# A change to a kernel

A Trainium2 kernel in Tile for eight cores. Each change is traced through the code before it is run; then its result is given, and at the end why.

## The inputs

From the reference program:

~~~python
kernel_name = 'mk_sandwich_d1_jaxref_r4_e679bc'
_drawn_inputs = setup_float32
def setup_float32(seed: int=0):
    np.random.seed(seed)
    _w = jnp.asarray
    def _L0_attn_setup():
        import jax, jax.numpy as jnp
        import numpy as np
        HIDDEN = 512
        N_HEADS = 16
        HEAD_DIM = HIDDEN // N_HEADS
        BATCH = 2
        SEQ = 512
        key = jax.random.key(0)
        ks = jax.random.split(key, 9)
        std = HIDDEN ** (-0.5)
        inp = {'hidden_states': jax.random.normal(ks[0], (BATCH, SEQ, HIDDEN), dtype=jnp.float32), 'q_w': jax.random.normal(ks[1], (HIDDEN, HIDDEN), dtype=jnp.float32) * std, 'k_w': jax.random.normal(ks[2], (HIDDEN, HIDDEN), dtype=jnp.float32) * std, 'v_w': jax.random.normal(ks[3], (HIDDEN, HIDDEN), dtype=jnp.float32) * std, 'o_w': jax.random.normal(ks[4], (HIDDEN, HIDDEN), dtype=jnp.float32) * std, 'q_b': jnp.zeros((HIDDEN,), dtype=jnp.float32), 'k_b': jnp.zeros((HIDDEN,), dtype=jnp.float32), 'v_b': jnp.zeros((HIDDEN,), dtype=jnp.float32), 'o_b': jnp.zeros((HIDDEN,), dtype=jnp.float32)}
        return inp
    _L0_attn_in = _L0_attn_setup()
    def _L0_ffn_setup():
        import jax, jax.numpy as jnp
        import numpy as np
        HIDDEN = 512
        INTER = 2048
        BATCH, LOCAL_SEQ = (2, 1024)
        key = jax.random.key(0)
        k1, k2, k3 = jax.random.split(key, 3)
        h_shard = jax.random.normal(k1, (BATCH, LOCAL_SEQ, HIDDEN), dtype=jnp.float32)
        w_gate_up = jax.random.normal(k2, (2 * INTER, HIDDEN), dtype=jnp.float32) * 0.02
        w_down = jax.random.normal(k3, (HIDDEN, INTER), dtype=jnp.float32) * 0.02
        return {'h_shard': h_shard, 'w_gate_up': w_gate_up, 'w_down': w_down}
    _L0_ffn_in = _L0_ffn_setup()
    _d = {'L0_attn_hidden_states': _L0_attn_in['hidden_states'], 'L0_attn_q_w': _L0_attn_in['q_w'], 'L0_attn_k_w': _L0_attn_in['k_w'], 'L0_attn_v_w': _L0_attn_in['v_w'], 'L0_attn_o_w': _L0_attn_in['o_w'], 'L0_attn_q_b': _L0_attn_in['q_b'], 'L0_attn_k_b': _L0_attn_in['k_b'], 'L0_attn_v_b': _L0_attn_in['v_b'], 'L0_attn_o_b': _L0_attn_in['o_b'], 'L0_ffn_w_gate_up': _L0_ffn_in['w_gate_up'], 'L0_ffn_w_down': _L0_ffn_in['w_down']}
    _x0 = _d['L0_attn_hidden_states']
    _d['L0_attn_hidden_states'] = jax.random.normal(jax.random.fold_in(jax.random.key(0), 1), (2, 1024, 512), dtype=_x0.dtype)
    del _x0
    return _d
def setup_float32(seed=0):
    import zlib
    import numpy as np
    out = dict(_drawn_inputs(seed))
    spreads = {'L0_attn_q_b': (0.0, 0.1),
     'L0_attn_k_b': (0.0, 0.1),
     'L0_attn_v_b': (0.0, 0.1),
     'L0_attn_o_b': (0.0, 0.1)}
    factors = {}
    for name, (base, spread) in spreads.items():
        noise = np.random.default_rng([zlib.crc32(name.encode()), seed]).standard_normal(out[name].shape)
        drawn = base * np.exp(spread * noise) if base else spread * noise
        out[name] = jnp.asarray(drawn.astype(out[name].dtype))
    for name, factor in factors.items():
        out[name] = (out[name] * factor).astype(out[name].dtype)
    return out
def setup_inputs():
    return {k: jnp.asarray(v).astype(jnp.bfloat16) for k, v in setup_float32(0).items()}
~~~

## The kernel

This version passes the check below.

~~~python
from concourse import mybir, bass
from concourse.libnrt import PhysicalAddress, get_dma_mask_from_physical, logical_to_physical_core_id
ET = mybir.EngineType
ALU = mybir.AluOpType
AF = mybir.ActivationFunctionType
BF = mybir.dt.bfloat16
F32 = mybir.dt.float32
EPS = 1e-5
SCALE = 1.0 / (32.0 ** 0.5)
GROUPS = [list(range(8))]
def input_shard_spec():
    r8 = ("core_a", "core_b", "hbm")
    j4 = ("core_b", "hbm")
    return {
        "L0_attn_hidden_states": ("core_a", None, None),
        "L0_attn_q_w": (j4, None),
        "L0_attn_k_w": (j4, None),
        "L0_attn_v_w": (j4, None),
        "L0_attn_q_b": (j4,),
        "L0_attn_k_b": (j4,),
        "L0_attn_v_b": (j4,),
        "L0_attn_o_w": (r8, None),
        "L0_ffn_w_gate_up": (r8, None),
        "L0_ffn_w_down": (None, r8),
    }
def peer_of(arm, rank):
    base = arm.logical - arm.logical % 8
    ph = logical_to_physical_core_id(base + rank, node_id_4=arm.node_id_4, trn_type="TRN2")
    return ph, PhysicalAddress.from_phys(ph)
def kernel(tc, ins, outs):
    nc = tc.nc
    x_in = ins["L0_attn_hidden_states"]
    out = outs[0]
    with (
        tc.sbuf_pool(name="const", bufs=1) as cp,
        tc.sbuf_pool(name="work", bufs=2) as wp,
        tc.sbuf_pool(name="pp", bufs=12) as ppool,
        tc.psum_pool(name="big", bufs=2) as big,
        tc.psum_pool(name="acc", bufs=1) as accp,
        tc.manual_schedule(),
    ):
        xt = cp.tile([128, 8, 512], BF, name="xt")
        xown = cp.tile([128, 2, 512], BF, name="xown")
        wq_raw = cp.tile([128, 3, 512], BF, name="wq_raw")
        o_raw = cp.tile([64, 512], BF, name="o_raw")
        gu_raw = cp.tile([128, 4, 512], BF, name="gu_raw")
        d_raw = cp.tile([128, 4, 256], BF, name="d_raw")
        qb = cp.tile([128, 1], BF, name="qb")
        kb = cp.tile([128, 1], BF, name="kb")
        qb32 = cp.tile([128, 1], F32, name="qb32")
        kb32 = cp.tile([128, 1], F32, name="kb32")
        vb = cp.tile([128, 128], BF, name="vb")
        ob = cp.tile([1, 512], BF, name="ob")
        ident = cp.tile([128, 128], BF, name="ident")
        trim = cp.tile([128, 128], BF, name="trim")
        ones = cp.tile([128, 128], BF, name="ones")
        onesj = cp.tile([128, 4, 32], BF, name="onesj")
        sel = cp.tile([128, 4, 4, 32], BF, name="sel")
        mhalf = cp.tile([128, 4], F32, name="mhalf")
        wqkvT = cp.tile([128, 3, 4, 128], BF, name="wqkvT")
        wa_snd = cp.tile([128, 256 + 1024], BF, name="wa_snd")
        wa = cp.tile([128, 8, 256 + 1024], BF, name="wa")
        wb_snd = cp.tile([128, 1024], BF, name="wb_snd")
        wbf = cp.tile([128, 8, 1024], BF, name="wbf")
        d_snd = cp.tile([128, 1024], BF, name="d_snd")
        wdf = cp.tile([128, 8, 1024], BF, name="wdf")
        o_snd = wa_snd[:, :256].rearrange("p (h c) -> p h c", h=4)
        wo = wa[:, :, :256].rearrange("p r (h c) -> p r h c", h=4)
        wgu = [w.rearrange("p r (q h c) -> p q r h c", q=2, h=4) for w in (wa[:, :, 256:], wbf[:])]
        wd = wdf[:].rearrange("p r (b h) -> p r b h", b=2)
        xnT = [cp.tile([128, 4, 4, 128], BF, name=f"xnT{t}") for t in range(2)]
        qT = [cp.tile([128, 512], BF, name=f"qT{t}") for t in range(2)]
        kT = [cp.tile([128, 512], BF, name=f"kT{t}") for t in range(2)]
        vv = [cp.tile([128, 4, 128], BF, name=f"vv{t}") for t in range(2)]
        at_snd = [cp.tile([128, 4, 128], BF, name=f"at_snd{t}") for t in range(2)]
        at_rcv = [cp.tile([128, 4, 128], BF, name=f"at_rcv{t}") for t in range(2)]
        fin = [[cp.tile([128, 256], BF, name=f"fin{t}{c}") for c in range(2)] for t in range(2)]
        fall = [[[cp.tile([128, 4, 256], BF, name=f"fall{t}{c}{b}") for b in range(2)] for c in range(2)] for t in range(2)]
        xv = x_in[0].rearrange("(n p) f -> p n f", p=128)
        guv = ins["L0_ffn_w_gate_up"].rearrange("(a p) h -> p a h", p=128)
        for n in range(4):
            nc.sync.dma_start(out=xt[:, n], in_=xv[:, n])
        for n in (0, 1):
            nc.sync.dma_start(out=wq_raw[:, n, :], in_=ins[f"L0_attn_{'qkv'[n]}_w"][:, :])
        nc.sync.dma_start(out=gu_raw[:, 0:2], in_=guv[:, 0:2])
        nc.sync.dma_start(out=o_raw[:], in_=ins["L0_attn_o_w"][:, :])
        nc.sync.dma_start(out=qb[:], in_=ins["L0_attn_q_b"].rearrange("(p o) -> p o", o=1))
        nc.sync.dma_start(out=kb[:], in_=ins["L0_attn_k_b"].rearrange("(p o) -> p o", o=1))
        nc.sync.dma_start(out=wq_raw[:, 2, :], in_=ins["L0_attn_v_w"][:, :])
        for n in (4, 6):
            nc.sync.dma_start(out=xt[:, n : n + 2], in_=xv[:, n : n + 2])
        nc.sync.dma_start(out=vb[:], in_=ins["L0_attn_v_b"].rearrange("(o f) -> o f", o=1).to_broadcast([128, 128]))
        nc.sync.dma_start(out=gu_raw[:, 2:4], in_=guv[:, 2:4])
        nc.sync.dma_start(out=d_raw[:], in_=ins["L0_ffn_w_down"].rearrange("(a p) i -> p a i", p=128))
        nc.sync.dma_start(out=ob[:], in_=ins["L0_attn_o_b"].rearrange("(o f) -> o f", o=1))
        pid = nc.sync.partition_id()
        xo = x_in[0].rearrange("(t k p) f -> k p t f", t=2, k=4, p=128)
        nc.sync.dma_start(out=xown[:], in_=xo[bass.ds(pid % 4, 1)].rearrange("k p t f -> p (k t) f"))
        nc.vector.memset(ones[:], 1.0)
        nc.vector.memset(mhalf[:], -0.5)
        nc.scalar.preload_act_table_set("exp_and_others")
        nc.gpsimd.memset(ident[:], 0.0)
        nc.gpsimd.affine_select(out=ident[:], in_=ident[:], compare_op=ALU.not_equal, fill=1.0, base=0, pattern=[[-1, 128]], channel_multiplier=1)
        nc.gpsimd.memset(trim[:], 1.0)
        nc.gpsimd.affine_select(out=trim[:], in_=trim[:], compare_op=ALU.is_ge, fill=0.0, base=0, pattern=[[1, 128]], channel_multiplier=-1)
        nc.gpsimd.memset(sel[:], 0.0)
        nc.gpsimd.affine_select(out=sel[:], in_=sel[:], compare_op=ALU.not_equal, fill=1.0, base=0, pattern=[[-1, 4], [-32, 4], [0, 32]], channel_multiplier=1)
        nc.gpsimd.memset(onesj[:], 0.0)
        for j in range(4):
            nc.gpsimd.memset(onesj[:].rearrange("p j (a b) -> p j a b", b=4)[:, j, :, j], 1.0)
        def warm_up(tile, n):
            for _ in range(n):
                nc.tensor.matmul(tile, ones[:], ones[:].unsqueeze(1).to_broadcast([128, 4, 128]), start=True, stop=True)
        def stats(src, tag):
            st = wp.tile([128, 6], F32, name=f"st_{tag}")
            mv = wp.tile([128, 2], F32, name=f"mv_{tag}")
            rs = wp.tile([128, 1], F32, name=f"rs_{tag}")
            ve = wp.tile([128, 1], F32, name=f"ve_{tag}")
            nc.vector.bn_stats(st[:], src)
            nc.vector.bn_aggr(mv[:], st[:])
            nc.vector.tensor_scalar(ve[:], mv[:, 1:2], EPS, None, ALU.add)
            nc.gpsimd.tensor_tensor(rs[:], ve[:], mhalf[:, 0:1], ALU.pow)
            return mv, rs
        def transposes(srcs, width, tag="big"):
            pt = (big if tag == "big" else accp).tile([128, 8, 128], BF, name="pt", tag=tag)
            for i, s in enumerate(srcs):
                nc.tensor.transpose(pt[:, i, :width], s, ident[: s.shape[0], : s.shape[0]])
            return pt[:, : len(srcs), :width]
        def exchange_attention(cc, t, sem):
            for arm in tc.SwitchCoreId([ET.Pool], n=128):
                r = arm.logical % 8
                tr = []
                for k in range(4):
                    _, pa = peer_of(arm, r // 4 * 4 + k)
                    tr.append(bass.RemoteDMATransfer(
                        dma_engine_mask=0xF << (4 * k), srcs=[at_snd[t][:, k]],
                        dsts=[bass.Dst(at_rcv[t][:, r % 4], rid=pa.rid, pnc=pa.pnc, write_sem=sem.sem)]))
                cc.remote_dma_fused(tr)
            cc.wait_inc(sem, 16, acquire=[at_rcv[t][:]])
        def to_rank0(cc, t, sems):
            for arm in tc.SwitchCoreId([ET.Pool], n=128):
                r = arm.logical % 8
                ph, pa = peer_of(arm, 0)
                mask = get_dma_mask_from_physical(int(arm) % 128, ph)
                for c in range(2):
                    sem = sems[(2 * (r // 4) + c) % len(sems)].sem
                    cc.remote_dma_fused([bass.RemoteDMATransfer(
                        dma_engine_mask=mask, srcs=[fin[t][c][:]],
                        dsts=[bass.Dst(fall[t][c][r // 4][:, r % 4], rid=pa.rid, pnc=pa.pnc, write_sem=sem)])])
                if r == 0:
                    n = [sum(get_dma_mask_from_physical(peer_of(arm, 4 * b + k)[0], ph).bit_count() for k in range(4)) for b in range(2)]
                    if len(sems) == 1:
                        cc.wait_inc(sems[0], 2 * sum(n), acquire=[f[:] for fc in fall[t] for f in fc])
                    else:
                        for b in range(2):
                            for c in range(2):
                                cc.wait_inc(sems[2 * b + c], n[b], acquire=[fall[t][c][b][:]])
        st0 = cp.tile([128, 8, 6], F32, name="st0")
        mv0 = cp.tile([128, 8, 2], F32, name="mv0")
        ve0 = cp.tile([128, 8], F32, name="ve0")
        rs0 = cp.tile([128, 8], F32, name="rs0")
        junk = cp.tile([128, 512], BF, name="junk")
        sums = cp.tile([128, 2, 2], F32, name="sums")
        msq = cp.tile([128, 2], F32, name="msq")
        xns = cp.tile([128, 8, 512], BF, name="xns")
        with tc.collective(replica_groups=GROUPS, shared_outs=[t[:] for t in (wa, wbf, wdf, *at_rcv, *fall[0][0], *fall[0][1])], sems=6) as cc:
            s_wa, s_at0, s_wb, s_wd, s_at1, s_out = cc.sems
            wt = big.tile([128, 512], F32, name="wt", tag="big")
            warm_up(wt[:], 11)
            def ln0_sums(t):
                n = 4 * t + 3
                nc.scalar.activation(junk[:], xt[:, n, :], AF.Identity, accum_out=sums[:, 0, t : t + 1])
                nc.scalar.activation(junk[:], xt[:, n, :], AF.Square, accum_out=sums[:, 1, t : t + 1])
            def ln0_stats(n):
                nc.vector.bn_stats(st0[:, n, :], xt[:, n, :])
                nc.vector.bn_aggr(mv0[:, n, :], st0[:, n, :])
            def ln0_eps(a, b):
                nc.vector.tensor_scalar(ve0[:, a:b], mv0[:, a:b, 1], EPS, None, ALU.add)
            def ln0_small(t):
                n = 4 * t + 3
                nc.vector.tensor_scalar(mv0[:, n, 0:1], sums[:, 0, t : t + 1], 1.0 / 512, None, ALU.mult)
                nc.vector.tensor_tensor(msq[:, t : t + 1], mv0[:, n, 0:1], mv0[:, n, 0:1], ALU.mult)
                nc.vector.tensor_scalar(ve0[:, n : n + 1], sums[:, 1, t : t + 1], 1.0 / 512, EPS, ALU.mult, ALU.add)
                nc.vector.tensor_tensor(ve0[:, n : n + 1], ve0[:, n : n + 1], msq[:, t : t + 1], ALU.subtract)
            def ln0_pow(a, b):
                nc.gpsimd.tensor_tensor(rs0[:, a:b], ve0[:, a:b], mhalf[:, : b - a], ALU.pow)
            def ln0_apply(n):
                nc.vector.tensor_scalar(xns[:, n, :], xt[:, n, :], mv0[:, n, 0:1], rs0[:, n : n + 1], ALU.subtract, ALU.mult)
            def ln0_turn(n, tag, copy):
                pt = transposes([xns[:, n + j, 128 * i : 128 * i + 128] for j in range(2) for i in range(4)], 128, tag)
                copy(xnT[n // 4][:, n % 4 : n % 4 + 2].rearrange("p j h f -> p (j h) f"), pt)
            def attn_weight(i, tag, copy):
                copy(wqkvT[:, i], transposes([wq_raw[:, i, 128 * h : 128 * h + 128] for h in range(4)], 128, tag))
            def gate_up_weight(g, tag, copy):
                pt = transposes([gu_raw[:, 2 * g + q, 128 * h : 128 * h + 128] for q in range(2) for h in range(4)], 128, tag)
                copy((wb_snd[:] if g else wa_snd[:, 256:]).rearrange("p (q c) -> p q c", c=128), pt)
            def down_weight(tag):
                pt = transposes([d_raw[:, a, 128 * b : 128 * b + 128] for b in range(2) for a in range(4)], 128, tag)
                nc.vector.tensor_copy(d_snd[:].rearrange("p (a f) -> p a f", f=128), pt)
            pqs = {}
            def proj(i, t, tag, engine, hs=range(4)):
                if 0 in hs:
                    pqs[i, t] = accp.tile([128, 512], F32, name=f"pq{i}", tag=tag)
                pq = pqs[i, t]
                for h in hs:
                    nc.tensor.matmul(pq[:], wqkvT[:, i, h, :], xnT[t][:, :, h, :], start=h == 0, stop=h == 3)
                if 3 not in hs:
                    return
                dst, bias = ((qT, qb32), (kT, kb32))[i]
                if engine is nc.scalar:
                    nc.scalar.activation(dst[t][:], pq[:], AF.Identity, bias=bias[:])
                else:
                    nc.vector.tensor_scalar(dst[t][:], pq[:], bias[:], None, ALU.add)
            pvs = {}
            def val(t, js):
                if 0 in js:
                    pvs[t] = accp.tile([128, 4, 128], F32, name="pv", tag=("po1", "ps0")[t])
                for j in js:
                    for h in range(4):
                        nc.tensor.matmul(pvs[t][:, j, :], xnT[t][:, j, h, :], wqkvT[:, 2, h, :], start=h == 0, stop=h == 3)
            def val_out(t):
                nc.vector.tensor_tensor(vv[t][:], pvs[t][:], vb[:].unsqueeze(1).to_broadcast([128, 4, 128]), ALU.add)
            steps = [(0, kts) for kts in ([0], [1], [2, 3])] + [(1, kts) for kts in ([0], [1], [2], [3], [4], [5], [6, 7])]
            accs = {}
            probs = {}
            def spans(step):
                t, kts = steps[step]
                at = 0
                for kt in kts:
                    j0 = max(0, kt - 4 * t)
                    w = 512 - 128 * j0
                    yield kt, j0, at, w
                    at += w
            def score(step, pr):
                t, kts = steps[step]
                sc = big.tile([128, 2, 512], F32, name="sc", tag="big")
                for kt, j0, at, w in spans(step):
                    for hh in range(2):
                        h = 2 * pr + hh
                        nc.tensor.matmul(sc[:, hh, at : at + w], kT[kt // 4][32 * h : 32 * h + 32, 128 * (kt % 4) : 128 * (kt % 4) + 128],
                                         qT[t][32 * h : 32 * h + 32, 128 * j0 :], start=True, stop=True)
                pt = ppool.tile([128, 2, 512], BF, name="P")
                nc.scalar.activation(pt[:, :, : at + w], sc[:, :, : at + w], AF.Exp, scale=SCALE)
                probs[step, pr] = pt
            def masks(step):
                t, kts = steps[step]
                for pr in range(2):
                    for kt, j0, at, w in spans(step):
                        if kt >= 4 * t:
                            p = probs[step, pr][:, :, at : at + 128]
                            if t:
                                nc.vector.tensor_tensor(p, p, trim[:].unsqueeze(1).to_broadcast([128, 2, 128]), ALU.mult)
                            else:
                                nc.gpsimd.affine_select(out=p, in_=p, compare_op=ALU.is_ge, fill=0.0, base=0, pattern=[[0, 2], [1, 128]], channel_multiplier=-1)
            def values(step):
                t, kts = steps[step]
                if kts[0] == 0:
                    accs[t] = (accp.tile([128, 512], F32, name="po", tag=f"po{t}"), accp.tile([128, 128], F32, name="ps", tag=f"ps{t}"))
                po, ps = accs[t]
                for kt, j0, at, w in spans(step):
                    for h in range(4):
                        nc.tensor.matmul(po[32 * h : 32 * h + 32, 128 * j0 :], vv[kt // 4][:, kt % 4, 32 * h : 32 * h + 32], probs[step, h // 2][:, h % 2, at : at + w],
                                         start=kt == 0, stop=kt == 4 * t + 3)
            def row_sums(step):
                t, kts = steps[step]
                po, ps = accs[t]
                for kt, j0, at, w in spans(step):
                    for j in range(j0, 4):
                        for h in range(4):
                            nc.tensor.matmul(ps[32 * h : 32 * h + 32, :], onesj[:, j, :], probs[step, h // 2][:, h % 2, at + 128 * (j - j0) : at + 128 * (j - j0) + 128],
                                             start=kt == 0 and j == 0, stop=kt == 4 * t + 3 and j == 3)
            def attend(step, *between):
                for pr in range(2):
                    score(step, pr)
                    for call in between[pr] if pr < len(between) else ():
                        call()
                if step < 3:
                    masks(step)
            def do(f, *args):
                return lambda: f(*args)
            recs = {}
            def invert(t):
                po, ps = accs[t]
                rec = wp.tile([128, 128], BF, name="rec")
                pc = wp.tile([128, 512], F32, name="pc")
                nc.scalar.copy(pc[:], po[:])
                with nc.allow_low_precision("probabilities are bf16"):
                    nc.vector.reciprocal(rec[:], ps[:])
                recs[t] = rec, pc
            def normalize(t):
                rec, pc = recs[t]
                rb = accp.tile([128, 4, 128], F32, name="rb", tag=f"ps{t}")
                for j in range(4):
                    nc.tensor.matmul(rb[:, j, :], sel[:, j].rearrange("p h d -> p (h d)"), rec[:], start=True, stop=True)
                nc.vector.tensor_tensor(at_snd[t][:].rearrange("p j f -> p (j f)"), pc[:], rb[:].rearrange("p j f -> p (j f)"), ALU.mult)
            mvx = cp.tile([128, 2, 2], F32, name="mvx")
            vxe = cp.tile([128, 2], F32, name="vxe")
            def own_stats():
                for t in range(2):
                    st = wp.tile([128, 6], F32, name="st_x")
                    nc.vector.bn_stats(st[:], xown[:, t, :])
                    nc.vector.bn_aggr(mvx[:, t, :], st[:])
                nc.vector.tensor_scalar(vxe[:], mvx[:, :, 1], EPS, None, ALU.add)
            def post_steps(t):
                po = accp.tile([128, 512], F32, name="pop", tag=f"po{t}")
                nc.tensor.matmul(po[:], ones[0:1, :], ob[:], start=True, stop=False)
                yield
                for k in range(4):
                    nc.tensor.matmul(po[:], at_rcv[t][:, k, :], wo[:, :, k, :], start=False, stop=k == 3)
                mv1, rs1 = stats(po[:], "b")
                cj = wp.tile([128, 512], F32, name="cj")
                cov = wp.tile([128, 1], F32, name="cov")
                nc.vector.scalar_tensor_tensor(cj[:], po[:], mv1[:, 0:1], xown[:, t, :], ALU.subtract, ALU.mult, accum_out=cov[:])
                nc.vector.tensor_scalar(cov[:], cov[:], 2.0 / 512, None, ALU.mult)
                yield
                ve = wp.tile([128, 1], F32, name="ve_c")
                rs2 = wp.tile([128, 1], F32, name="rs_c")
                nc.vector.scalar_tensor_tensor(ve[:], mv1[:, 1:2], rs1[:], cov[:], ALU.mult, ALU.add)
                nc.vector.scalar_tensor_tensor(ve[:], ve[:], rs1[:], vxe[:, t : t + 1], ALU.mult, ALU.add)
                nc.gpsimd.tensor_tensor(rs2[:], ve[:], mhalf[:, 0:1], ALU.pow)
                xr = wp.tile([128, 512], F32, name="xr")
                nc.vector.scalar_tensor_tensor(xr[:], po[:], rs1[:], xown[:, t, :], ALU.mult, ALU.add)
                c1 = wp.tile([128, 1], F32, name="c1")
                m2 = wp.tile([128, 1], F32, name="m2")
                nc.vector.tensor_tensor(c1[:], mv1[:, 0:1], rs1[:], ALU.mult)
                nc.vector.tensor_tensor(m2[:], c1[:], mvx[:, t, 0:1], ALU.add)
                yield
                xn = wp.tile([128, 512], BF, name="xn2")
                nc.vector.tensor_scalar(xn[:], xr[:], m2[:], rs2[:], ALU.subtract, ALU.mult)
                yield
                xn2T = wp.tile([128, 4, 128], BF, name="xn2T")
                pt = transposes([xn[:, 128 * i : 128 * i + 128] for i in range(4)], 128, f"po{t}")
                nc.vector.tensor_copy(xn2T[:], pt)
                x1 = wp.tile([128, 512], F32, name="x1")
                nc.gpsimd.tensor_scalar(x1[:], xr[:], c1[:], None, ALU.subtract)
                yield x1, xn2T
            acts = {}
            def gate_up(t, xn2T, p, tags=None, mid=()):
                if p == 0:
                    acts[t] = wp.tile([128, 4, 4, 128], BF, name="act")
                if tags:
                    gu = [accp.tile([128, 4, 128], F32, name=f"pg{u}", tag=tag)[:] for u, tag in enumerate(tags)]
                else:
                    pg = big.tile([128, 2, 4, 128], F32, name="pg", tag="big")
                    gu = [pg[:, u] for u in range(2)]
                for u in range(2):
                    for rr in range(4):
                        for h in range(4):
                            nc.tensor.matmul(gu[u][:, rr, :], wgu[p // 2][:, p % 2, 4 * u + rr, h, :], xn2T[:, h, :], start=h == 0, stop=h == 3)
                    if u == 0:
                        for call in mid:
                            call()
                sg = wp.tile([128, 4, 128], F32, name="sg")
                nc.scalar.activation(sg[:], gu[0], AF.Tanh, scale=0.5)
                hg = wp.tile([128, 4, 128], F32, name="hg")
                nc.vector.scalar_tensor_tensor(hg[:], sg[:], 1.0, gu[0], ALU.add, ALU.mult)
                nc.vector.scalar_tensor_tensor(acts[t][:, p], hg[:], 0.5, gu[1], ALU.mult, ALU.mult)
            def down(t, x1, between=lambda p: None):
                act = acts[t]
                pd = [accp.tile([128, 256], F32, name=f"pd{c}", tag=f"{n}{t}") for c, n in enumerate(("po", "ps"))]
                st = wp.tile([128, 2, 6], F32, name="st_d")
                for i, (ps_, c) in enumerate((((0, 1, 2), 0), ((0, 1, 2), 1), ((3,), 0), ((3,), 1))):
                    for p in ps_:
                        for rr in range(4):
                            it = 4 * rr + p
                            nc.tensor.matmul(pd[c][:], act[:, p, rr, :], wd[:, it // 2, it % 2, 256 * c : 256 * c + 256], start=p + rr == 0, stop=p + rr == 6)
                    if ps_ == (3,):
                        nc.vector.bn_stats(st[:, c, :], pd[c][:])
                    between(i)
                mv = wp.tile([128, 2], F32, name="mv_d")
                rs = wp.tile([128, 1], F32, name="rs_d")
                ve = wp.tile([128, 1], F32, name="ve_d")
                nc.vector.bn_aggr(mv[:], st[:].rearrange("p c s -> p (c s)"))
                nc.vector.tensor_scalar(ve[:], mv[:, 1:2], EPS, None, ALU.add)
                nc.gpsimd.tensor_tensor(rs[:], ve[:], mhalf[:, 0:1], ALU.pow)
                y = wp.tile([128, 2, 256], F32, name="y")
                for c in range(2):
                    nc.vector.tensor_scalar(y[:, c, :], pd[c][:], mv[:, 0:1], None, ALU.subtract)
                for c in range(2):
                    nc.vector.scalar_tensor_tensor(fin[t][c][:], y[:, c, :], rs[:], x1[:, 256 * c : 256 * c + 256], ALU.mult, ALU.add)
            def fill(tag, n):
                warm_up(accp.tile([128, 512], F32, name="fill", tag=tag)[:], n)
            ln0_stats(0)
            ln0_stats(1)
            ln0_eps(0, 2)
            ln0_pow(0, 2)
            ln0_sums(0)
            attn_weight(0, "po0", nc.scalar.copy)
            attn_weight(1, "ps0", nc.scalar.copy)
            gate_up_weight(0, "po1", nc.scalar.copy)
            ln0_stats(2)
            ln0_eps(2, 3)
            ln0_small(0)
            ln0_pow(2, 4)
            ln0_apply(0)
            ln0_apply(1)
            ln0_turn(0, "big", nc.scalar.copy)
            ln0_apply(2)
            ln0_apply(3)
            nc.vector.tensor_copy(o_snd, transposes([o_raw[:, 128 * h : 128 * h + 128] for h in range(4)], 64, "ps1"))
            cc.remote_dma_broadcast_einops(wa[:], wa_snd[:], remote_sem=s_wa, repeat="R p f -> S p R f")
            cc.wait_inc(s_wa, 16, acquire=[wa[:]])
            ln0_turn(2, "big", nc.vector.tensor_copy)
            nc.vector.tensor_copy(qb32[:], qb[:])
            nc.vector.tensor_copy(kb32[:], kb[:])
            attn_weight(2, "ps1", nc.vector.tensor_copy)
            ln0_sums(1)
            proj(0, 0, "po0", nc.scalar)
            proj(1, 0, "ps0", nc.scalar)
            ln0_stats(4)
            ln0_stats(5)
            ln0_eps(4, 6)
            ln0_pow(4, 6)
            ln0_stats(6)
            ln0_eps(6, 7)
            ln0_small(1)
            ln0_pow(6, 8)
            val(0, (0, 1, 2))
            for n in range(4, 8):
                ln0_apply(n)
            attend(0, [do(val, 0, (3,))], [do(fill, "ps1", 1), do(ln0_turn, 4, "ps0", nc.vector.tensor_copy)])
            attend(1, [], [do(ln0_turn, 6, "po0", nc.vector.tensor_copy), do(fill, "ps1", 1)])
            val_out(0)
            attend(2, [], [do(proj, 0, 1, "ps1", nc.vector)])
            own_stats()
            values(0)
            row_sums(0)
            attend(3, [do(values, 1), do(row_sums, 1)], [do(values, 2), do(row_sums, 2), do(invert, 0)])
            post = post_steps(0)
            made = []
            def step_post():
                made.append(next(post))
            attend(4, [do(proj, 1, 1, "ps1", nc.vector, (0, 1)), do(normalize, 0), do(gate_up_weight, 1, "po0", nc.vector.tensor_copy)], [do(proj, 1, 1, "ps1", nc.vector, (2, 3)), step_post])
            exchange_attention(cc, 0, s_at0)
            cc.remote_dma_broadcast_einops(wbf[:], wb_snd[:], remote_sem=s_wb, repeat="R p f -> S p R f")
            cc.wait_inc(s_wb, 16, acquire=[wbf[:]])
            attend(5, [do(down_weight, "ps0")], [step_post])
            cc.remote_dma_broadcast_einops(wdf[:], d_snd[:], remote_sem=s_wd, repeat="R p f -> S p R f")
            cc.wait_inc(s_wd, 16, acquire=[wdf[:]])
            attend(6, [do(values, 3), do(row_sums, 3)], [do(val, 1, (0, 1, 2, 3))])
            attend(7, [step_post, do(values, 4), do(row_sums, 4)], [step_post])
            attend(8, [do(values, 5), do(row_sums, 5), step_post])
            state0 = made[-1]
            val_out(1)
            masks(7)
            score(9, 0)
            gate_up(0, state0[1], 0, ("po0", "ps0"), [do(score, 9, 1), do(masks, 8), do(masks, 9)])
            for step in (6, 7, 8, 9):
                values(step)
                row_sums(step)
            invert(1)
            gate_up(0, state0[1], 1, mid=[do(normalize, 1)])
            exchange_attention(cc, 1, s_at1)
            gate_up(0, state0[1], 2)
            post = post_steps(1)
            made = []
            step_post()
            step_post()
            gate_up(0, state0[1], 3, mid=[step_post])
            def during(p):
                if p == 1:
                    step_post()
            step_post()
            down(0, state0[0], between=during)
            to_rank0(cc, 0, [s_out])
        with tc.collective(replica_groups=GROUPS, shared_outs=[f[:] for fc in fall[1] for f in fc], sems=4) as cc:
            for p in range(4):
                gate_up(1, made[-1][1], p)
            down(1, made[-1][0])
            to_rank0(cc, 1, cc.sems)
        ov = out.rearrange("b (t j p) (c f) -> t c b p j f", t=2, j=4, p=128, c=2)
        for t in range(2):
            with tc.If(pid == 0):
                for b in range(2):
                    for c in range(2):
                        nc.sync.dma_start(out=ov[t, c, b], in_=fall[t][c][b][:])
~~~

## The check

Each version is built for the chip and then run in the instruction-level simulator with its race detector on. The run must end, and the outputs must be finite and agree with the reference within bounds. A version can fail by a data race, a semaphore race, a deadlock, NaN or inf, wrong values, a read of memory that it has not written, or a refusal by the build. The simulator fills memory that was never written with NaN and refuses most reads of bytes that still belong to an earlier tile. Tile gives a tile its slot at its first write; tiles of one tag take their slots in the order in which the code first writes them, while other ready work may be reordered; a deadlock over slots is found when the kernel is built.

## Change 1, to the kernel above

~~~diff
--- before.py
+++ after.py
@@ -204,8 +204,12 @@
                 pq = pqs[i, t]
                 for h in hs:
                     nc.tensor.matmul(pq[:], wqkvT[:, i, h, :], xnT[t][:, :, h, :], start=h == 0, stop=h == 3)
-                if 3 not in hs:
+                if 3 in hs:
+                    proj_out(i, t, engine)
+            def proj_out(i, t, engine):
+                if engine is None:
                     return
+                pq = pqs[i, t]
                 dst, bias = ((qT, qb32), (kT, kb32))[i]
                 if engine is nc.scalar:
                     nc.scalar.activation(dst[t][:], pq[:], AF.Identity, bias=bias[:])
@@ -287,8 +291,60 @@
                 with nc.allow_low_precision("probabilities are bf16"):
                     nc.vector.reciprocal(rec[:], ps[:])
                 recs[t] = rec, pc
+            flags = {}
+            def check(t):
+                rec, _ = recs[t]
+                cl = wp.tile([128, 128], BF, name="cl")
+                eq = wp.tile([128, 128], BF, name="eq")
+                cnt = wp.tile([128, 1], F32, name="cnt")
+                cntb = wp.tile([128, 1], BF, name="cntb")
+                nc.vector.tensor_scalar(cl[:], rec[:], 1e-20, 1e20, ALU.max, ALU.min)
+                nc.vector.scalar_tensor_tensor(eq[:], cl[:], 0.0, rec[:], ALU.add, ALU.is_equal, accum_out=cnt[:])
+                nc.vector.tensor_copy(cntb[:], cnt[:])
+                tot = accp.tile([128, 1], F32, name="tot", tag=f"po{t}")
+                nc.tensor.matmul(tot[:], ones[:], cntb[:], start=True, stop=True)
+                flag = cp.tile([128, 1], mybir.dt.int32, name=f"flag{t}")
+                nc.vector.tensor_scalar(flag[:], tot[:], 16383.5, None, ALU.is_lt)
+                flags[t] = flag
+            def fallback(t):
+                unsafe = nc.values_load(flags[t][0:1, 0:1], min_val=0, max_val=1)
+                with tc.If(unsafe > 0, preferred_fallthrough_block=False):
+                    bias = xns[:, 0:4, :]
+                    nc.gpsimd.memset(bias, 0.0)
+                    nc.gpsimd.affine_select(out=bias, in_=bias, compare_op=ALU.is_ge, fill=-3e38, base=0, pattern=[[128, 4], [-1, 512]], channel_multiplier=1)
+                    n = 512 * (t + 1)
+                    for j in range(4):
+                        for h in range(4):
+                            ss = wp.tile([128, 2, 512], F32, name="ss", bufs=1)
+                            for g in range(t + 1):
+                                sc = accp.tile([128, 512], F32, name="sc_s", tag=f"po{t}")
+                                nc.tensor.matmul(sc[:], qT[t][32 * h : 32 * h + 32, 128 * j : 128 * j + 128], kT[g][32 * h : 32 * h + 32, :], start=True, stop=True)
+                                if g == t:
+                                    nc.vector.tensor_tensor(ss[:, g, :], sc[:], bias[:, j, :], ALU.add)
+                                else:
+                                    nc.vector.tensor_copy(ss[:, g, :], sc[:])
+                            sv = ss[:, : t + 1].rearrange("p g k -> p (g k)")
+                            mx = wp.tile([128, 1], F32, name="mx")
+                            sm = wp.tile([128, 1], F32, name="sm")
+                            pr = wp.tile([128, 8, 128], BF, name="pr_s", bufs=1)
+                            pf = pr[:, : 4 * t + 4].rearrange("p i k -> p (i k)")
+                            nc.vector.tensor_reduce(mx[:], sv, mybir.AxisListType.X, ALU.max)
+                            nc.vector.tensor_scalar(mx[:], mx[:], -SCALE, None, ALU.mult)
+                            nc.scalar.activation(pf, sv, AF.Exp, bias=mx[:], scale=SCALE, accum_out=sm[:])
+                            nc.vector.reciprocal(sm[:], sm[:])
+                            nc.vector.tensor_scalar(pf, pf, sm[:], None, ALU.mult)
+                            pt = accp.tile([128, 8, 128], BF, name="pt_s", tag=f"ps{t}")
+                            pts = wp.tile([128, 8, 128], BF, name="pts", bufs=1)
+                            for i in range(4 * t + 4):
+                                nc.tensor.transpose(pt[:, i, :], pr[:, i, :], ident[:])
+                            nc.vector.tensor_copy(pts[:, : 4 * t + 4], pt[:, : 4 * t + 4])
+                            o = accp.tile([128, 128], F32, name="o_s", tag=f"po{t}")
+                            for i in range(4 * t + 4):
+                                nc.tensor.matmul(o[32 * h : 32 * h + 32, :], vv[i // 4][:, i % 4, 32 * h : 32 * h + 32], pts[:, i, :], start=i == 0, stop=i == 4 * t + 3)
+                            nc.vector.tensor_copy(at_snd[t][32 * h : 32 * h + 32, j, :], o[32 * h : 32 * h + 32, :])
             def normalize(t):
                 rec, pc = recs[t]
+                check(t)
                 rb = accp.tile([128, 4, 128], F32, name="rb", tag=f"ps{t}")
                 for j in range(4):
                     nc.tensor.matmul(rb[:, j, :], sel[:, j].rearrange("p h d -> p (h d)"), rec[:], start=True, stop=True)
@@ -430,8 +486,12 @@
             made = []
             def step_post():
                 made.append(next(post))
-            attend(4, [do(proj, 1, 1, "ps1", nc.vector, (0, 1)), do(normalize, 0), do(gate_up_weight, 1, "po0", nc.vector.tensor_copy)], [do(proj, 1, 1, "ps1", nc.vector, (2, 3)), step_post])
+            attend(4, [do(proj, 1, 1, "ps1", None, (0, 1)), do(normalize, 0)], [do(proj, 1, 1, "ps1", None, (2, 3))])
+            fallback(0)
             exchange_attention(cc, 0, s_at0)
+            proj_out(1, 1, nc.vector)
+            gate_up_weight(1, "po0", nc.vector.tensor_copy)
+            step_post()
             cc.remote_dma_broadcast_einops(wbf[:], wb_snd[:], remote_sem=s_wb, repeat="R p f -> S p R f")
             cc.wait_inc(s_wb, 16, acquire=[wbf[:]])
             attend(5, [do(down_weight, "ps0")], [step_post])
@@ -449,7 +509,7 @@
                 values(step)
                 row_sums(step)
             invert(1)
-            gate_up(0, state0[1], 1, mid=[do(normalize, 1)])
+            gate_up(0, state0[1], 1, mid=[do(normalize, 1), do(fallback, 1)])
             exchange_attention(cc, 1, s_at1)
             gate_up(0, state0[1], 2)
             post = post_steps(1)
~~~

### Trace

1. The hunks in order.
   - `proj`/`proj_out`: the copy out of `pq` (tags `po0`, `ps0`, `ps1`) becomes its own function, and `engine is None` postpones it.
   - New `check(t)`: tiles `cl`, `eq`, `cnt`, `cntb`, `tot` (tag `po{t}`) and `flag{t}`.
   - New `fallback(t)`: a runtime `tc.If` that uses `xns[:, 0:4]`, `ss`, `mx`, `sm`, `pr_s`, `pts` and tags `po{t}`, `ps{t}`, and rewrites `at_snd[t]`.
   - `normalize` calls `check(t)` first.
   - In `attend(4)`, `gate_up_weight(1)`, the K copy and `step_post` move behind `exchange_attention(cc, 0, s_at0)`.
   - `fallback(1)` is added to the `mid` of `gate_up(0, …, 1)`.

2. `proj`: does any call lose its copy? For `proj(0, 0, "po0", nc.scalar)`, `hs=range(4)` contains 3, so `proj_out(0, 0, nc.scalar)` runs as before. For `(0, 1)` with `None`, 3 is absent. For `(2, 3)` with `None`, `proj_out` returns at once. The late `proj_out(1, 1, nc.vector)` takes `pqs[1, 1]` and writes `kT[1]`. The first reader of `kT[1]` is a score with kt=4. `steps[7]` is `(1, [4])`, and `attend(7)` comes later. Steps 4, 5 and 6 have kt=1, 2, 3 and use `kT[0]`. The order holds.

3. Does holding `pq` longer in `ps1` block its slot? Between `(0, 1)` and `proj_out(1, 1)` the writes go to `po0` and `ps0` (`tot`, `rb`, the `fallback(0)` tiles) and to `big`. The next `ps1` tile is `ps` of t=1, first written by `row_sums(3)` in `attend(6)`, after `proj_out`. No cycle forms there.

4. Slot order on `po0`. The list is `po` (last read by `nc.scalar.copy(pc[:], po[:])`), `tot`, then `sc_s` and `o_s` inside the If, then `pt` of `gate_up_weight`, then `pop`. `tot` is read only by the `is_lt` instruction, before the If. In the fallback each head writes `sc_s`, which is copied to `ss`, and then `o_s`, which is copied to `at_snd`. Each tile's last reader precedes the next tile's first write. On `ps0`, `ps` is read by the reciprocal, `rb` by the multiply, `pt_s` by the copy to `pts`, and then `down_weight` takes the slot. At t=1, `pg` sits in `big`, `normalize(1)` and `fallback(1)` use only `po1` and `ps1`, and `po`/`ps` of t=1 ended with `invert(1)`. Later `pop` for t=1 takes `po1`. The chains close.

5. Which way does the branch go? `ps` row 32h+d is the sum for query block d % 4, because `onesj` has ones in columns with `b == j`. So all 128×128 entries are positive sums of exponentials. The operands are projections of normalized rows, so `rec` is far from both 1e-20 and 1e20. `cl` in bf16 then equals `rec` exactly. `eq` is 1 everywhere and `cnt` is 128, exact in bf16. The all-ones matmul gives 128·128 = 16384, which is not below 16383.5, so the flag is 0. One miss would give 127, also exact, and at most 16383, hence flag 1. Does `accum_out` sum? The `cov` of `post_steps` needs a sum with op1 `mult`, so the same instruction form adds here. The branch is skipped with these inputs.

6. If it were taken, would it be right? The bias keeps 128j + p − k ≥ 0 and fills −3e38, which bf16 holds. For j=0, p=0 only k=0 survives; for j=3, p=127 all 512 do. For t=1, g=0 is unmasked and g=1 masked. The row maximum times −SCALE is the bias of the Exp. `o` has columns 128 and rows 32h:32h+32, the layout of `at_snd[t][:, j, :]`. `xns[:, 0:4]` was last read by `ln0_turn(0)` and `ln0_turn(2)`, both earlier. `vv[1]` is written by `val_out(1)` before `fallback(1)`. The values agree with the fast path.

7. Operand legality. `tensor_tensor(ss, sc, bias)` has one PSUM input, and the Trainium skill allows a VectorE instruction at most one. GpSimd touches only `xns` in SBUF. Matmul and transpose outputs are in PSUM; the transposes write bf16 from bf16, with unit step and runs of 128. `flag` is an int32 SBUF write. The new bf16 outputs are elementwise, and the accumulators `cnt` and `sm` are F32. The positional order of `tensor_reduce(mx[:], sv, mybir.AxisListType.X, ALU.max)` and the `bufs=1` argument of `tile` rest on signatures not printed in full.

8. SBUF space, in bytes per partition with 32-byte padding. The `const` pool including mid-kernel tiles and both flags is 133536. `work`, old tiles: 42432. `work`, new: `cl` and `eq` 1024, four small tiles twice 256, `ss` 4096, `pr_s` and `pts` 4096, so 9472. `pp` is 12·2048 = 24576. The total is 210016 against about 208 KiB = 212992. It fits by about 2,800 bytes. PSUM stays at 4 banks for `big` and 4 for the accumulator tags, because each new tile is at most 2 KiB.

9. Does the send wait for the right data? `exchange_attention` reads `at_snd[t]` after both `normalize` and the If in program order, and Tile tracks both writers. `wb_snd` is written by the moved `gate_up_weight(1)` before its broadcast. `step_post` starts the `pop` group after the exchange call. The next `step_post`, in `attend(5)`, reads `at_rcv[0]` as before. No remote instruction or `wait_inc` lies inside the If, so cores that branch differently still make the same increments.

10. Is the If safe amid open work? `pg` in `gate_up(0, …, 1)` has its u=0 half finished (`stop=h == 3`) and u=1 not begun, and the If touches other banks. `flag{t}` is written by VectorE before `values_load` reads it; the load goes through Tile, which places the wait. Exp and Tanh share `exp_and_others`, so a skipped branch leaves no wrong table.

11. Weighing. No fault was found. The riskiest new access is the register load of `flags[t][0:1, 0:1]`, closed by the earlier `nc.vector.tensor_scalar(flag[:], tot[:], 16383.5, None, ALU.is_lt)`. The remaining doubt is a builder refusal over space or a signature, or the handling of an If inside the collective. The forecast is a pass.

Verdict before the run: it passes the check (chance of passing: 75 in 100).

### Result

The version passed the check.

## Why change 1 passed

A near version deadlocked:

~~~text
concourse.bass_interp.DeadlockException: Deadlock detected!
Tile sc_s_1440 (needed by I-1434, BassTileConditionalBlock from kernel.py::311) is waiting for a slot of tag 'big' of pool 'big' (bufs=2); only 1 of that tag's slots is held (by pg_1386), but this control-flow block can't start until as many are free as its body uses.
If the tiles on a line above must be live at the same time, raise bufs= for their tag or give some of them another tag.
Core 0, ins I-1975, InstMatmult from kernel.py::405 deadlocked waiting for instruction I-1434, BassTileConditionalBlock from kernel.py::311 to start in instruction I-1975
[cut]
~~~

From that version to this one:

~~~diff
--- before.py
+++ after.py
@@ -315,14 +315,13 @@
                     n = 512 * (t + 1)
                     for j in range(4):
-                        o = accp.tile([128, 128], F32, name="o_s", tag=f"po{t}")
                         for h in range(4):
-                            sc = big.tile([128, 2, 512], F32, name="sc_s", tag="big")
                             ss = wp.tile([128, 2, 512], F32, name="ss", bufs=1)
                             for g in range(t + 1):
-                                nc.tensor.matmul(sc[:, g, :], qT[t][32 * h : 32 * h + 32, 128 * j : 128 * j + 128], kT[g][32 * h : 32 * h + 32, :], start=True, stop=True)
+                                sc = accp.tile([128, 512], F32, name="sc_s", tag=f"po{t}")
+                                nc.tensor.matmul(sc[:], qT[t][32 * h : 32 * h + 32, 128 * j : 128 * j + 128], kT[g][32 * h : 32 * h + 32, :], start=True, stop=True)
                                 if g == t:
-                                    nc.vector.tensor_tensor(ss[:, g, :], sc[:, g, :], bias[:, j, :], ALU.add)
+                                    nc.vector.tensor_tensor(ss[:, g, :], sc[:], bias[:, j, :], ALU.add)
                                 else:
-                                    nc.vector.tensor_copy(ss[:, g, :], sc[:, g, :])
+                                    nc.vector.tensor_copy(ss[:, g, :], sc[:])
                             sv = ss[:, : t + 1].rearrange("p g k -> p (g k)")
                             mx = wp.tile([128, 1], F32, name="mx")
@@ -340,7 +339,8 @@
                                 nc.tensor.transpose(pt[:, i, :], pr[:, i, :], ident[:])
                             nc.vector.tensor_copy(pts[:, : 4 * t + 4], pt[:, : 4 * t + 4])
+                            o = accp.tile([128, 128], F32, name="o_s", tag=f"po{t}")
                             for i in range(4 * t + 4):
                                 nc.tensor.matmul(o[32 * h : 32 * h + 32, :], vv[i // 4][:, i % 4, 32 * h : 32 * h + 32], pts[:, i, :], start=i == 0, stop=i == 4 * t + 3)
-                        nc.vector.tensor_copy(at_snd[t][:, j, :], o[:])
+                            nc.vector.tensor_copy(at_snd[t][32 * h : 32 * h + 32, j, :], o[32 * h : 32 * h + 32, :])
             def normalize(t):
                 rec, pc = recs[t]
~~~

The weakest place is `fallback(1)`, called from `mid` of `gate_up(0, state0[1], 1, …)`. There `pg` holds one of the two `big` slots: its u=0 matmuls are issued, and its u=1 matmuls come after the block.

The message states the deciding rule: a control-flow block cannot start until as many slots of a tag are free as its body uses. The near version took `sc` from `big` for every head, and only one of the two was held, so its body needed both slots. `pg_1386` held one. The block waited for it, while `pg`'s remaining matmuls (the named `InstMatmult`: counted on from the `tc.If` at line 311, line 405 is the `gu[u]` matmul of `gate_up`) waited for the block I-1434.

Here the body takes PSUM only through `tag=f"po{t}"` and `tag=f"ps{t}"`, one slot each. Both are free on entry for t=1: `nc.scalar.copy(pc[:], po[:])` ends `po`, the `is_lt` instruction ends `tot`, and the multiply into `at_snd` ends `rb`. For t=0 the same reads free them, since `gate_up_weight(1, "po0", …)` and the first `step_post` now follow `fallback(0)`.

Moving `o` and its copy into the head loop is needed too. With `sc` on `po{t}`, one `o` spanning four heads would stay open when head 1 writes `sc` (not run). Now each `o_s` is allocated after the scores and copied out per head.

On a chip. No chip run of this version is shown, and a pass in the simulator leaves that open.

The trace in hindsight. The forecast was right. Step 4 decided it: `pg` sits in `big` while the fallback uses only `po1` and `ps1`, whose earlier tiles are all read out before the If. The trace tested slots tile by tile and never stated that the whole block must find its slots free on entry. The space sum recounts to 210016 bytes, leaving about 2,800. Step 7 rested on signatures not printed in full; the pass settles those, the space and the If inside the collective for the build. The taken branch of step 6 is not shown to have run, because step 5 makes the flag 0.

To carry over. When a runtime conditional is placed inside a half-finished computation, count per pool tag the slots its whole body uses against those still held by tiles whose remaining accesses come after the block.
